# Reordering the attention pipeline across TensorE, ScalarE and VectorE: scores issued a group ahead, exponentials interleaved with evictions, rank reads split from slot computation

A Trainium2 kernel in raw Bass, reviewed for correctness before it was run.

## The reference

~~~python
import numpy as np
import jax
import jax.numpy as jnp
def _softmax(x, axis=-1):
    return jax.nn.softmax(x, axis=axis)
def _gelu(x):
    return jax.nn.gelu(x, approximate=True)
def _silu(x):
    return jax.nn.silu(x)
def _sigmoid(x):
    return jax.nn.sigmoid(x)
def _layernorm(x, axis=-1, eps=1e-05):
    m = jnp.mean(x, axis=axis, keepdims=True)
    v = jnp.var(x, axis=axis, keepdims=True)
    return (x - m) / jnp.sqrt(v + eps)
def _scatter_add(tgt, idx, src, axis=0):
    return tgt.at[idx].add(src)
def _segment_sum(src, seg, n):
    return jax.ops.segment_sum(src, seg, n)
kernel_name = 'mk_lm_tower_d1_tok_ids1024_r4_ae537c'
def setup_inputs(seed: int=0):
    np.random.seed(seed)
    _w = jnp.asarray
    def _rec_inputs():
        import jax
        import jax.numpy as jnp
        _rk = jax.random.key(seed)
        x = jax.random.randint(jax.random.fold_in(_rk, 1), (2, 2048), 0, 64, jnp.int32)
        return x
    x = _rec_inputs()
    def _L0_tok_setup():
        import jax, jax.numpy as jnp
        import numpy as np
        N_FFT = 64
        HOP = 64
        NUM_FREQ = N_FFT // 2 + 1
        def _stft_mag(sig, window):
            L = sig.shape[1]
            pad = N_FFT // 2
            x = jnp.pad(sig, ((0, 0), (pad, pad)), mode='reflect')
            n_frames = 1 + L // HOP
            idx = jnp.arange(n_frames)[:, None] * HOP + jnp.arange(N_FFT)[None, :]
            frames = x[:, idx] * window
            spec = jnp.fft.rfft(frames, axis=-1)
            r, im = (spec.real, spec.imag)
            m2 = r * r + im * im
            mag = jnp.where(m2 == 0, 0.0, jnp.sqrt(jnp.where(m2 == 0, 1.0, m2)))
            return (mag, n_frames)
        def _linear_interp_last(feat, out_len):
            in_len = feat.shape[-1]
            coord = jnp.clip((jnp.arange(out_len) + 0.5) * (in_len / out_len) - 0.5, 0.0, in_len - 1.0)
            i0 = jnp.floor(coord).astype(jnp.int32)
            i1 = jnp.minimum(i0 + 1, in_len - 1)
            w = (coord - i0).astype(feat.dtype)
            return feat[..., i0] * (1.0 - w) + feat[..., i1] * w
        key = jax.random.key(seed)
        k0, k1, k2 = jax.random.split(key, 3)
        B, L, V, d_model = (2, 256, 64, 256)
        d_emb = int(d_model * 0.7)
        d_stft = d_model - d_emb
        input_ids = jax.random.randint(k0, (B, L), 0, V)
        emb_table = jax.random.normal(k1, (V, d_emb), jnp.float32) * 0.02
        proj_w = jax.random.normal(k2, (d_stft, V * NUM_FREQ), jnp.float32) * 0.02
        proj_b = jnp.zeros((d_stft,), jnp.float32)
        n = jnp.arange(N_FFT, dtype=jnp.float32)
        window = 0.5 * (1.0 - jnp.cos(2.0 * jnp.pi * n / N_FFT))
        return {'input_ids': input_ids, 'emb_table': emb_table, 'proj_w': proj_w, 'proj_b': proj_b, 'window': window}
    _L0_tok_all = _L0_tok_setup()
    _L0_tok_in = {k: v for k, v in _L0_tok_all.items() if k in ('emb_table', 'proj_w', 'proj_b', 'window')}
    del _L0_tok_all
    def _L0_attn_setup():
        import jax, jax.numpy as jnp
        import numpy as np
        H = 256
        W_CTX = 2
        def _local_attention(x, Wq, bq, Wk, bk, Wv, bv):
            B, S, Hd = x.shape
            Q = x @ Wq + bq
            K = x @ Wk + bk
            V = x @ Wv + bv
            w = W_CTX
            win = 2 * w + 1
            idx = jnp.arange(S)[:, None] + jnp.arange(-w, w + 1)[None, :]
            valid = (idx >= 0) & (idx < S)
            idx_c = jnp.clip(idx, 0, S - 1)
            Kw = K[:, idx_c]
            Vw = V[:, idx_c]
            scores = jnp.einsum('bsh,bswh->bsw', Q, Kw) / jnp.sqrt(jnp.float32(Hd))
            scores = jnp.where(valid[None], scores, -jnp.inf)
            probs = jax.nn.softmax(scores, axis=-1)
            return jnp.einsum('bsw,bswh->bsh', probs, Vw)
        key = jax.random.key(seed)
        ks = jax.random.split(key, 7)
        B, S = (4, 512)
        sd = 1.0 / np.sqrt(H)
        inp = {'sequence_output': jax.random.normal(ks[0], (B, S, H), dtype=jnp.float32), 'Wq': jax.random.uniform(ks[1], (H, H), jnp.float32, -sd, sd), 'bq': jax.random.uniform(ks[2], (H,), jnp.float32, -sd, sd), 'Wk': jax.random.uniform(ks[3], (H, H), jnp.float32, -sd, sd), 'bk': jax.random.uniform(ks[4], (H,), jnp.float32, -sd, sd), 'Wv': jax.random.uniform(ks[5], (H, H), jnp.float32, -sd, sd), 'bv': jax.random.uniform(ks[6], (H,), jnp.float32, -sd, sd)}
        return inp
    _L0_attn_all = _L0_attn_setup()
    _L0_attn_in = {k: v for k, v in _L0_attn_all.items() if k in ('Wq', 'bq', 'Wk', 'bk', 'Wv', 'bv')}
    del _L0_attn_all
    def _L0_ffn_setup():
        import math
        import jax, jax.numpy as jnp
        import numpy as np
        E = 8
        K = 2
        CF = 1.25
        D = 256
        F = 512
        B, S = (4, 512)
        key = jax.random.key(seed)
        ks = jax.random.split(key, 8)
        sd = 1.0 / math.sqrt(D)
        sf = 1.0 / math.sqrt(F)
        return {'x': jax.random.normal(ks[0], (B, S, D), jnp.float32), 'router_w': jax.random.normal(ks[1], (D, E), jnp.float32) * sd, 'router_b': jnp.zeros((E,), jnp.float32), 'w1': jax.random.normal(ks[2], (E, D, F), jnp.float32) * sd, 'b1': jax.random.normal(ks[3], (E, F), jnp.float32) * 0.01, 'w2': jax.random.normal(ks[4], (E, F, D), jnp.float32) * sf, 'b2': jax.random.normal(ks[5], (E, D), jnp.float32) * 0.01}
    _L0_ffn_all = _L0_ffn_setup()
    _L0_ffn_in = {k: v for k, v in _L0_ffn_all.items() if k in ('router_w', 'router_b', 'w1', 'b1', 'w2', 'b2')}
    del _L0_ffn_all
    return {'x': x, 'L0_tok_emb_table': _L0_tok_in['emb_table'], 'L0_tok_proj_w': _L0_tok_in['proj_w'], 'L0_tok_proj_b': _L0_tok_in['proj_b'], 'L0_tok_window': _L0_tok_in['window'], 'L0_attn_Wq': _L0_attn_in['Wq'], 'L0_attn_bq': _L0_attn_in['bq'], 'L0_attn_Wk': _L0_attn_in['Wk'], 'L0_attn_bk': _L0_attn_in['bk'], 'L0_attn_Wv': _L0_attn_in['Wv'], 'L0_attn_bv': _L0_attn_in['bv'], 'L0_ffn_router_w': _L0_ffn_in['router_w'], 'L0_ffn_router_b': _L0_ffn_in['router_b'], 'L0_ffn_w1': _L0_ffn_in['w1'], 'L0_ffn_b1': _L0_ffn_in['b1'], 'L0_ffn_w2': _L0_ffn_in['w2'], 'L0_ffn_b2': _L0_ffn_in['b2']}
def reference(x, L0_tok_emb_table, L0_tok_proj_w, L0_tok_proj_b, L0_tok_window, L0_attn_Wq, L0_attn_bq, L0_attn_Wk, L0_attn_bk, L0_attn_Wv, L0_attn_bv, L0_ffn_router_w, L0_ffn_router_b, L0_ffn_w1, L0_ffn_b1, L0_ffn_w2, L0_ffn_b2):
    import jax
    import jax.numpy as jnp
    def _L0_tok_ref(input_ids, emb_table, proj_w, proj_b, window):
        import jax, jax.numpy as jnp
        import numpy as np
        N_FFT = 64
        HOP = 64
        NUM_FREQ = N_FFT // 2 + 1
        def _stft_mag(sig, window):
            L = sig.shape[1]
            pad = N_FFT // 2
            x = jnp.pad(sig, ((0, 0), (pad, pad)), mode='reflect')
            n_frames = 1 + L // HOP
            idx = jnp.arange(n_frames)[:, None] * HOP + jnp.arange(N_FFT)[None, :]
            frames = x[:, idx] * window
            spec = jnp.fft.rfft(frames, axis=-1)
            r, im = (spec.real, spec.imag)
            m2 = r * r + im * im
            mag = jnp.where(m2 == 0, 0.0, jnp.sqrt(jnp.where(m2 == 0, 1.0, m2)))
            return (mag, n_frames)
        def _linear_interp_last(feat, out_len):
            in_len = feat.shape[-1]
            coord = jnp.clip((jnp.arange(out_len) + 0.5) * (in_len / out_len) - 0.5, 0.0, in_len - 1.0)
            i0 = jnp.floor(coord).astype(jnp.int32)
            i1 = jnp.minimum(i0 + 1, in_len - 1)
            w = (coord - i0).astype(feat.dtype)
            return feat[..., i0] * (1.0 - w) + feat[..., i1] * w
        B, L = input_ids.shape
        V = emb_table.shape[0]
        word_embeds = emb_table[input_ids]
        sig = jax.nn.one_hot(input_ids, V, dtype=jnp.float32)
        sig = jnp.transpose(sig, (0, 2, 1)).reshape(B * V, L)
        mag, T = _stft_mag(sig, window)
        feat = mag.reshape(B, V, T, NUM_FREQ).transpose(0, 3, 1, 2)
        feat = feat.reshape(B, NUM_FREQ * V, T)
        up = _linear_interp_last(feat, L)
        stft_feat = jnp.transpose(up, (0, 2, 1))
        stft_enc = stft_feat @ proj_w.T + proj_b
        return jnp.concatenate([word_embeds, stft_enc], axis=-1)
    def _L0_attn_ref(sequence_output, Wq, bq, Wk, bk, Wv, bv):
        import jax, jax.numpy as jnp
        import numpy as np
        H = 256
        W_CTX = 2
        def _local_attention(x, Wq, bq, Wk, bk, Wv, bv):
            B, S, Hd = x.shape
            Q = x @ Wq + bq
            K = x @ Wk + bk
            V = x @ Wv + bv
            w = W_CTX
            win = 2 * w + 1
            idx = jnp.arange(S)[:, None] + jnp.arange(-w, w + 1)[None, :]
            valid = (idx >= 0) & (idx < S)
            idx_c = jnp.clip(idx, 0, S - 1)
            Kw = K[:, idx_c]
            Vw = V[:, idx_c]
            scores = jnp.einsum('bsh,bswh->bsw', Q, Kw) / jnp.sqrt(jnp.float32(Hd))
            scores = jnp.where(valid[None], scores, -jnp.inf)
            probs = jax.nn.softmax(scores, axis=-1)
            return jnp.einsum('bsw,bswh->bsh', probs, Vw)
        return _local_attention(sequence_output, Wq, bq, Wk, bk, Wv, bv)
    def _L0_ffn_ref(x, router_w, router_b, w1, b1, w2, b2):
        import math
        import jax, jax.numpy as jnp
        import numpy as np
        E = 8
        K = 2
        CF = 1.25
        D = 256
        F = 512
        B, S = (4, 512)
        b, s, d = x.shape
        xf = x.reshape(-1, d)
        T = b * s
        A = T * K
        cap = max(1, int(math.ceil(CF * A / E)))
        logits = xf @ router_w + router_b
        probs = jax.nn.softmax(logits, axis=-1)
        topk_p, topk_i = jax.lax.top_k(probs, K)
        topk_p = topk_p / jnp.clip(topk_p.sum(-1, keepdims=True), 1e-09)
        a_tok = jnp.repeat(jnp.arange(T), K)
        a_exp = topk_i.reshape(-1)
        a_w = topk_p.reshape(-1)
        order = jnp.argsort(a_exp)
        se, st, sw = (a_exp[order], a_tok[order], a_w[order])
        counts = jnp.bincount(se, length=E)
        starts = jnp.cumsum(counts) - counts
        rank = jnp.arange(A) - starts[se]
        keep = rank < cap
        slot = jnp.where(keep, se * cap + rank, E * cap)
        buf = jnp.zeros((E * cap + 1, d), x.dtype).at[slot].set(xf[st])
        buf = buf[:-1].reshape(E, cap, d)
        h = jax.nn.gelu(jnp.einsum('ecd,edf->ecf', buf, w1) + b1[:, None, :], approximate=False)
        eo = jnp.einsum('ecf,efd->ecd', h, w2) + b2[:, None, :]
        eo_flat = jnp.concatenate([eo.reshape(E * cap, d), jnp.zeros((1, d), x.dtype)], axis=0)
        w = jnp.where(keep, sw, 0.0)[:, None]
        out = jnp.zeros_like(xf).at[st].add(eo_flat[slot] * w)
        return out.reshape(b, s, d)
    h = _L0_tok_ref(x, L0_tok_emb_table, L0_tok_proj_w, L0_tok_proj_b, L0_tok_window)
    h = h + _L0_attn_ref(_layernorm(h, axis=-1), L0_attn_Wq, L0_attn_bq, L0_attn_Wk, L0_attn_bk, L0_attn_Wv, L0_attn_bv)
    h = h + _L0_ffn_ref(_layernorm(h, axis=-1), L0_ffn_router_w, L0_ffn_router_b, L0_ffn_w1, L0_ffn_b1, L0_ffn_w2, L0_ffn_b2)
    return h
_drawn_inputs = setup_inputs
def setup_inputs(seed=0):
    import zlib
    import numpy as np
    out = dict(_drawn_inputs(seed))
    spreads = {'L0_tok_proj_b': (0.0, 0.1), 'L0_ffn_router_b': (0.0, 0.1)}
    factors = {'L0_attn_Wq': 8.0,
     'L0_attn_bq': 38.272,
     'L0_attn_Wk': 8.0,
     'L0_attn_bk': 64.0,
     'L0_ffn_b1': 8.0,
     'L0_ffn_b2': 7.482}
    for name, (base, spread) in spreads.items():
        noise = np.random.default_rng([zlib.crc32(name.encode()), seed]).standard_normal(out[name].shape)
        drawn = base * np.exp(spread * noise) if base else spread * noise
        out[name] = jnp.asarray(drawn.astype(out[name].dtype))
    for name, factor in factors.items():
        out[name] = (out[name] * factor).astype(out[name].dtype)
    return out
~~~

## The kernel before

This version passed the check below.

Parts that the change does not touch are left out, as marked.

~~~python
from contextlib import ExitStack
import numpy as np
import concourse.bass as bass
from concourse import mybir
ALU = mybir.AluOpType
ACT = mybir.ActivationFunctionType
AX = mybir.AxisListType
F32 = mybir.dt.float32
F16 = mybir.dt.float16
BF16 = mybir.dt.bfloat16
I32 = mybir.dt.int32
P = 128
B, L = 2, 2048
TOK = B * L
V, NF, FR = 64, 33, 33
H, DE = 256, 179
DS = H - DE
NFP = 17
KZ = V + FR + 1
GRP, NG = 512, TOK // 512
NT = TOK // P
TPG = GRP // P
WCTX = 2
WIN = GRP + 2 * WCTX
KEYS = P + 2 * WCTX
EVEN = KZ - 2
HW = WIN // 2
OW = H + 8 + 1
E, FF = 8, 512
CAP = 1280
ST = CAP // P
UNIT = 2 * P
UPE = CAP // UNIT
NU = E * UPE
POS = (2 * TOK + E * (UNIT - 1)) // UNIT
BOTH = ((2 * TOK + E * (P - 1)) // P) // 2
SMALL = POS - BOTH
EARLY = 7
EARLY_CHUNKS = 2
RY = 8
AHEAD = 7
BATCH = 4
FT = FF // P
STAGES = 10
EXTRA = 384
KEX = 2 * WCTX
XB = 8
GB = 4
RING = 16
ROW = H + 16
META = E + 1
FAR = 32768.0
CHUNKS = ((0, 2), (2, 2), (4, 2), (6, 2))
EPS = 1e-5
SEGS = 4
SEG = WIN // SEGS
SEG_ROWS = NG // 2 * SEGS
LOW_ON_DVE = (0, 1, 2, 11, 12, 13, 14, 15)
BY_PRODUCT = 2
TINY = 1e-30
FLOOR = -88.0
SEED, SEED_A, SEED_B = 0x5F1FFFF9, 0.703952253, 2.38924456
R_GAIN = 0.375 * SEED_A
DFT_SCALE = 256.0
X_SCALE = 16.0
W_SCALE = 256.0
FRAMES_PER_BANK = 512 // (2 * NFP)
C_DFT = 0
C_IOTA = C_DFT + 4 * NFP
C_PART = C_IOTA + P
C_ID = C_PART + 1
C_TRI = C_ID + P
C_SUM = C_TRI + P
C_ROW97 = C_SUM + 2 * SEG_ROWS - 1
C_TOK = C_ROW97 + KZ
C_PREF = C_TOK + NT
C_BASE = C_PREF + E
C_LIM = C_BASE + E
C_DUMP = C_LIM + E
C_PAD = C_DUMP + 2 * NT
C_BLOCK = C_PAD + ST
C_FULL = C_BLOCK + TPG
C_MORE = C_FULL + NU
C_SOME = C_MORE + NU
C_ROW = C_SOME + NU
C_EXPERT = C_ROW + 1
C_INSIDE = C_EXPERT + 1
NCONST = C_INSIDE + 1
# ... lines 89 to 92 left out
def build(nc, ids_frames, ids_win, window, emb, proj_w, proj_b, wq, wk, wv, bqk, bv, wr, br,
          w1, b1, w2, b2, consts, frames_of, masks, out):
    with ExitStack() as ctx:
        def sb(name, shape, dt=F32):
            return ctx.enter_context(nc.sbuf_tensor(name, shape, dt))
        def sem(name):
            return ctx.enter_context(nc.semaphore(name))
# ... lines 100 to 192 left out
        def route(dims, dt=F32):
# ... lines 194 to 196 left out
            return ap
        lg, ex, c1, p2, c2, far, cell = (route([8, E]) for _ in range(7))
        oh = route([2, 8, E])
        both = route([2, 8, E])
# ... lines 201 to 231 left out
        bank = [ctx.enter_context(nc.psum_tensor(f"bank{i}", [P, 512], F32)) for i in range(8)]
        bank_s = [bank[0], bank[1]]
        at_ = 2 * KEYS + 8 * E
        ranks = bank[1][:, 2 * KEYS:at_]
        totals = bank[1][0:NU, at_:at_ + E]
        flags = bank[1][0:NU, at_ + E:at_ + E + NU]
        listed = bank[1][0:1, at_ + E + NU:at_ + E + 4 * NU]
        assert at_ + E + 4 * NU <= 512
        slot_rows = nc.dram_tensor("slot_rows", [E * CAP + 2 * TOK, ROW], F32, kind="Internal").ap()
        slot_x = slot_rows.bitcast(F16)
        inv_dram = nc.dram_tensor("inv_rows", [NG, WIN], F32, kind="Internal").ap()
# ... lines 243 to 292 left out
        def chunk_tiles(c):
            first, n = CHUNKS[c]
            return range(TPG * first, TPG * (first + n))
        def ended(g):
            return [c for c, (first, n) in enumerate(CHUNKS) if first + n - 1 == g]
        def chunk_of(n):
# ... lines 299 to 310 left out
        def unit_values(engine, column, first):
            turn, last = (0, EARLY) if first < EARLY else (1, min(first + BATCH, POS))
            values = nc.values_load_multi_w_load_instructions(
                table[0:1, turn, column, first:last], engines=[engine],
                min_val=0, max_val=(UNIT * (NU - 1), E - 1)[column],
                skip_runtime_bounds_check_because="the table holds places of a sort of NU units and constants")[1]
            return {first + n: value for n, value in enumerate(values)}
        def new_values(p):
# ... lines 319 to 494 left out
        def _(act):
# ... lines 496 to 541 left out
            pair_high(7)
            def copy_g(g):
                act.wait_ge(g_done, g + 1)
                wait(act, s_done, g)
                nc.scalar.activation(gT, bank[4][0:KZ, :], ACT.Copy).then_inc(g_ready, 1)
            def copy_ut(g):
# ... lines 548 to 551 left out
                nc.scalar.activation(utE, bank[5][0:TPG * KEX, TPG * KZ:(TPG + 1) * KZ],
                                     ACT.Copy).then_inc(ut_ready, 1)
            def exps(g, t):
                if t == 0:
                    wait(act, pt_done, g)
# ... lines 557 to 563 left out
            def rows_high(c, tiles):
                act.wait_ge(r_ready, c + 1)
                act.wait_ge(filled, 16 * (E + 1))
                for n in tiles:
# ... lines 568 to 571 left out
                    nc.scalar.activation(x2[:, n % RING, 0:H], hc[:, n, 0:H], ACT.Copy,
                                         scale=r16[:, n:n + 1]).then_inc(x_hi, 1)
            def residual_rows(g, tiles=range(TPG)):
                wait(act, hout_sent[g % 2], 16 * (g // 2))
                for t in tiles:
                    n = TPG * g + t
                    act.wait_ge(hc_ready, n + 1)
                    nc.scalar.activation(hout[:, g % 2, t, :], hc[:, n, 0:H], ACT.Identity,
                                         bias=hc[:, n, OW - 1:OW]).then_inc(hout_ready, 1)
            def route_halves(c):
                n = len(chunk_tiles(c))
                act.wait_ge(second_ready, c + 1)
                nc.scalar.activation(half[:, 0:n], m2_[:, 0:n], ACT.Tanh, scale=-0.5).then_inc(half_ready, 1)
            def evict(g, t):
                n = TPG * g + t
                act.wait_ge(o_done, n + 1)
                nc.scalar.activation(hc[:, n, :], bank[6 + t % 2][:, 0:OW], ACT.Copy).then_inc(hc_ready, 1)
            def attend(g):
                more, more2 = g + 1 < NG, g + 2 < NG
                act.wait_ge(mix_done, g + 1)
                wait(act, o_done, TPG * g)
                nc.scalar.activation(yT, bank[2][0:KZ, :], ACT.Copy).then_inc(mix_ready, 1)
                if g and more:
                    residual_rows(g - 1, range(2))
                if g <= 2:
                    stages_of_rows(g)
                if not more:
                    for c in ended(g - 2):
                        rows_high(c, chunk_tiles(c)[6:])
                    for t in range(TPG):
                        evict(g, t)
                else:
                    evict(g, 0)
                    if g:
                        residual_rows(g - 1, range(2, 3))
                    evict(g, 1)
                    if g:
                        residual_rows(g - 1, range(3, 4))
                    exps(g + 1, 0)
                    evict(g, 2)
                    exps(g + 1, 1)
                    exps(g + 1, 2)
                    evict(g, 3)
                    exps(g + 1, 3)
                if more:
                    for c in ended(g - 1):
                        route_halves(c)
                if g < 2:
                    pair_high(14 + g)
                if more:
                    for c in ended(g - 1):
                        rows_high(c, chunk_tiles(c)[0:1])
                    for c in ended(g - 2):
                        rows_high(c, chunk_tiles(c)[6:7])
                    copy_ut(g + 1)
                    for c in ended(g - 1):
                        rows_high(c, chunk_tiles(c)[1:3])
                    for c in ended(g - 2):
                        rows_high(c, chunk_tiles(c)[7:])
                    copy_prT(g + 1)
                if not more:
                    residual_rows(g - 1)
                if more2:
                    copy_g(g + 2)
                if more:
                    for c in ended(g - 1):
                        rows_high(c, chunk_tiles(c)[3:6])
                if g == 3:
                    act.wait_ge(ld_b2, 16)
                    nc.scalar.activation(b2s.rearrange("p e c -> p (e c)"), b2s.rearrange("p e c -> p (e c)"),
                                         ACT.Copy, scale=X_SCALE * W_SCALE).then_inc(b2_ready, 1)
                if g == NG - 2:
                    nc.scalar.activation(warm[:, 0:1], epsr[:, :], ACT.Gelu)
            def stages_of_rows(g):
                act.wait_ge(stage_free, pool_lows(2 * E))
                act.wait_ge(stage_free_v, LOW_ON_DVE.index(13 + g) + 1)
            copy_g(0)
            for n in range(8, 11):
                pair_high(n)
            deviations(1)
            nc.scalar.activation(warm[:, 1:2], epsr[:, :], ACT.Exp)
            for t in range(TPG):
                exps(0, t)
            copy_ut(0)
            pair_high(11)
            copy_prT(0)
            copy_g(1)
            pair_high(12)
            pair_high(13)
            for g in range(NG):
                attend(g)
            last = len(CHUNKS) - 1
            def gelu(p, j):
                n = FT * p + j
                act.wait_ge(l1_done, n + 1)
# ... lines 667 to 681 left out
            for p in range(POS):
# ... lines 683 to 685 left out
                for j in range(FT):
# ... lines 687 to 697 left out
                    if (p, j) == (1, 3):
                        residual_rows(NG - 1)
                    for tile in tiles_after(p, j):
                        weighted(*tile)
        @block.vector
        def _(dve):
# ... lines 704 to 801 left out
            def normed_by_product(g):
                for hf, spread in enumerate((bank[2], bank[5])):
                    cols = slice(hf * HW, (hf + 1) * HW)
                    dve.wait_ge(spread_done, 2 * g + hf + 1)
                    nc.vector.tensor_tensor(u[0:KZ - 1, g, cols], zall[0:KZ - 1, g, cols], spread[0:KZ - 1, 0:HW],
# ... lines 807 to 810 left out
                nc.vector.tensor_copy(uE[:, g, :].rearrange("k (t c) -> k t c", c=KEX),
                                      firsts(u[:, g, :])).then_inc(uE_ready, 1)
            def scores(g):
                dve.wait_ge(s_done, g + 1)
                wait(dve, exp_done, TPG * g)
# ... lines 816 to 841 left out
            stt, copy = nc.vector.scalar_tensor_tensor, nc.vector.tensor_copy
            var_steps, rt_steps = [0], [0]
            def var_step(ins):
                ins.then_inc(var_chain, 1)
                var_steps[0] += 1
                return var_steps[0]
            def step(ins):
                ins.then_inc(rt_chain, 1)
                rt_steps[0] += 1
                return rt_steps[0]
            def deviation(c):
                tiles = chunk_tiles(c)
                dve.wait_ge(stats_ready, tiles[-1] + 1)
                at_ = slice(tiles[0], tiles[-1] + 1)
                d, v, hv, r, out_r = gap[:, at_], var2[:, at_], half_v[:, at_], seed[:, at_], r16[:, at_]
                step_ = var_step(tt(d, stats[:, at_, 1], stats[:, at_, 4], ALU.subtract))
                sum_ = var_step(stt(v, stats[:, at_, 2], EPS * H, stats[:, at_, 5], ALU.add, ALU.add))
                dve.wait_ge(var_chain, step_)
                step_ = var_step(stt(d, d, 0.25 / (X_SCALE * R_GAIN) ** 2, d, ALU.mult, ALU.mult))
# ... lines 861 to 883 left out
            def first_choice(c):
                tiles = chunk_tiles(c)
                n, at_ = len(tiles), slice(tiles[0], tiles[-1] + 1)
                l, c_ = lg[:, 0:n, :], c1[:, 0:n, :]
                dve.wait_ge(rt_chain, rt_steps[0]) if rt_steps[0] else None
                done = step(stt(l, hc[:, at_, H:H + E], 1.0 / X_SCALE,
                                r16[:, at_].unsqueeze(2).to_broadcast([P, n, E]), ALU.mult, ALU.mult))
                dve.wait_ge(scattered, 16) if c == 0 else None
                dve.wait_ge(rt_chain, done)
# ... lines 893 to 905 left out
            def second_choice(c):
                tiles = chunk_tiles(c)
                n, at_ = len(tiles), slice(tiles[0], tiles[-1] + 1)
                p_, c_ = p2[:, 0:n, :], c2[:, 0:n, :]
                a, b = oh[:, 0, 0:n, :], oh[:, 1, 0:n, :]
                dve.wait_ge(rt_chain, rt_steps[0])
                wait(dve, half_ready, c)
                done = step(stt(p_, a, 2 * FLOOR, ex[:, 0:n, :], ALU.mult, ALU.add))
                dve.wait_ge(rt_chain, done)
                red(m2_[:, 0:n], p_, AX.X, ALU.max).then_inc(second_ready, 1)
                dve.wait_ge(second_ready, c + 1)
                done = step(tt(c_, p_, over_e(m2_, n), ALU.is_equal))
                dve.wait_ge(rt_chain, done)
                done = step(tt(c_, c_, over_t(C_PREF, n), ALU.mult))
                dve.wait_ge(rt_chain, done)
                done = step(red(k2[:, 0:n], c_, AX.X, ALU.max))
                dve.wait_ge(rt_chain, done)
                done = step(tt(b, c_, over_e(k2, n), ALU.is_equal))
                dve.wait_ge(rt_chain, done)
                tt(counts[:, at_, :], a, b, ALU.add).then_inc(counts_ready, 1)
                step(tt(both[:, 0, 0:n, :], a, b, ALU.subtract))
            def row_weights(c):
                tiles = chunk_tiles(c)
                n = len(tiles)
                at_ = slice(tiles[0], tiles[-1] + 1)
                lean, side = both[:, 0, 0:n, :], both[:, 1, 0:n, :]
                dve.wait_ge(half_ready, c + 1)
                dve.wait_ge(rt_chain, rt_steps[0])
                dve.wait_ge(counts_ready, c + 1)
                done = step(stt(side, lean, 0.5 / (X_SCALE * W_SCALE), over_e(half, n), ALU.mult, ALU.mult))
                dve.wait_ge(filled, 16 * (E + 1))
                if tiles[0] >= RING:
                    for old in sorted({chunk_of(m - RING) for m in tiles}):
                        dve.wait_ge(sent_low[old], 16 * len(chunk_tiles(old)))
                        dve.wait_ge(sent_high[old], 16 * len(chunk_tiles(old)))
                to = tiles[0] % RING
                step(copy(x2i[:, to:to + n, H], con[:, C_TOK + tiles[0]:C_TOK + tiles[0] + n]))
                dve.wait_ge(rt_chain, done)
                done = step(stt(x2w[:, to:to + n, H + 1:H + META], counts[:, at_, :], 0.5 / (X_SCALE * W_SCALE), side,
                                ALU.mult, ALU.add))
                dve.wait_ge(rt_chain, done)
            def places(c):
                tiles = chunk_tiles(c)
                n, at_ = len(tiles), slice(tiles[0], tiles[-1] + 1)
                rank = ranks[:, 0:n * E].rearrange("p (t e) -> p t e", e=E)
                f, w_ = far[:, 0:n, :], cell[:, 0:n, :]
                dve.wait_ge(ranks_done, c + 1)
                done = step(tt(f, rank, over_t(C_LIM, n), ALU.is_ge))
                dve.wait_ge(rt_chain, done)
                stt(w_, f, FAR, rank, ALU.mult, ALU.add).then_inc(ranks_read, 1)
                dve.wait_ge(ranks_read, c + 1)
                done = step(tt(both[:, :, 0:n, :], oh[:, :, 0:n, :],
                               w_.unsqueeze(1).to_broadcast([P, 2, n, E]), ALU.mult))
                dve.wait_ge(rt_chain, done)
                done = step(red(picked[:, :, 0:n], both[:, :, 0:n, :], AX.X, ALU.add))
                dve.wait_ge(rt_chain, done)
                step(tt(ordered[:, 0, 0:n], picked[:, 0, 0:n], picked[:, 1, 0:n], ALU.min))
                done = step(tt(ordered[:, 1, 0:n], picked[:, 0, 0:n], picked[:, 1, 0:n], ALU.max))
                dve.wait_ge(rt_chain, done)
                dump = con[:, C_DUMP:C_DUMP + 2 * NT].rearrange("p (s t) -> p s t", s=2)
                tt(slots[:, :, at_], ordered[:, :, 0:n], dump[:, :, at_], ALU.min).then_inc(slots_ready, 1)
                dve.wait_ge(slots_ready, c + 1)
                if c + 1 < len(CHUNKS):
                    done = step(red(newly, counts[:, at_, :].rearrange("p t e -> p e t"), AX.X, ALU.add))
                    dve.wait_ge(rt_chain, done)
                    done = step(tt(before[:, :], before[:, :], newly, ALU.add))
                    dve.wait_ge(rt_chain, done)
                    copy(before_b[:, :], before[:, :]).then_inc(before_ready, 1)
                    dve.wait_ge(before_ready, c + 1)
            diagonal = con[0:NU, C_ID:C_ID + NU]
            def own_key(keys, to):
                done = step(tt(under, keys, diagonal, ALU.mult))
                dve.wait_ge(rt_chain, done)
                done = step(red(to, under, AX.X, ALU.add))
                dve.wait_ge(rt_chain, done)
            def rank_keys():
                step(tt(under, key, mine.to_broadcast([NU, NU]), ALU.is_lt))
                done = step(tt(run_under, key, run_key.to_broadcast([NU, NU]), ALU.is_lt))
                dve.wait_ge(rt_chain, done)
                step(red(place, under, AX.X, ALU.add))
                done = step(red(run_place, run_under, AX.X, ALU.add))
                dve.wait_ge(rt_chain, done)
            def of_units(column):
# ... lines 989 to 1004 left out
            def small_ones():
# ... lines 1006 to 1009 left out
                dve.wait_ge(totals_read, 2)
                dve.wait_ge(rt_chain, rt_steps[0])
                done = step(tt(under, under, run_under, ALU.add))
                dve.wait_ge(rt_chain, done)
# ... lines 1014 to 1018 left out
            def order_late():
# ... lines 1020 to 1041 left out
                dve.wait_ge(rt_chain, done)
                done = step(tt(due_late, due, due_late, ALU.min))
                dve.wait_ge(rt_chain, done)
                step(stt(due, due, -16.0 * SMALL, due_late, ALU.add, ALU.max))
                dve.wait_ge(rt_chain, rt_steps[0])
                tt(turns, con[0:NU, C_IOTA + 1:C_IOTA + 1 + NU], place.to_broadcast([NU, NU]),
                   ALU.is_equal).then_inc(order_ready, 1)
            def copy_table(turn):
                dve.wait_ge(listed_done, turn + 1)
                if turn == 0:
                    step(copy(early_key, flags))
                copy(table[0:1, turn, :, :].rearrange("o c u -> o (c u)"), listed).then_inc(table_ready, 1)
            def rows_low(c, tiles):
                for n in tiles:
                    dve.wait_ge(x_hi, n + 1)
                    row = x2[:, n % RING, :]
                    stt(row[:, H:2 * H], hc[:, n, 0:H], r16[:, n:n + 1], row[:, 0:H],
                        ALU.mult, ALU.subtract).then_inc(x_lo, 1)
            def attend(g):
                more, more2 = g + 1 < NG, g + 2 < NG
                if more:
                    scores(g + 1)
                if more2:
                    normed(g + 2)
                for c in ended(g - 1):
                    second_choice(c)
                for c in ended(g - 2):
                    rows_low(c, chunk_tiles(c)[4:6])
                spreads(g, range(2))
                if more:
                    probs(g + 1)
                spreads(g, range(2, TPG))
                if more:
                    last_keys(g + 1)
                if g < 2:
                    pair_low(14 + g)
                for c in ended(g - 1):
                    row_weights(c)
                    rows_low(c, chunk_tiles(c)[:4])
                    if g == 6:
                        copy_table(0)
                    places(c)
                for c in ended(g - 2):
                    rows_low(c, chunk_tiles(c)[6:])
                if g == 5:
                    order_early()
                for c in ended(g):
                    deviation(c)
                    first_choice(c)
            normed_by_product(0)
            times_z(4)
            times_z(5)
            times_z(6)
            normed_by_product(1)
            dve.wait_ge(ld_mask, 16)
            scores(0)
            times_z(7)
            invert(1)
            probs(0)
            dve.wait_ge(v_done, 1)
            centre(tb, bank[2][0:KZ, :].rearrange("p (b c) -> p b c", b=B), 2, v_chain, tb_centred)
            last_keys(0)
            pair_low(11)
            dve.wait_ge(tvT_done, 1)
            nc.vector.tensor_copy(tvT[:, :, :, :].rearrange("p k b z -> p (k b z)"),
                                  bank[5][:, 0:2 * B * KZ]).then_inc(tvT_ready, 1)
            dve.wait_ge(lr_done, 1)
            for n, dst in enumerate((ta, tb)):
                nc.vector.tensor_copy(dst[:, :, H:H + E],
                                      bank[6][0:KZ, n * B * E:(n + 1) * B * E].rearrange(
                                          "p (b e) -> p b e", b=B)).then_inc(tabs_ready, 1)
            pair_low(12)
            pair_low(13)
            for g in range(NG - 1):
                attend(g)
            last = len(CHUNKS) - 1
            expert = {}
            def pair(p, j):
                n = FT * p + j
                if j == 0:
                    wait(dve, y_done, tile_number(p - 1, 0) if p > 1 else 0)
                dve.wait_ge(gelu_done, n + 1)
                cols = slice(0, rows_of(p))
                ts(hT[:, p % 2, 0, j, cols], gel[:, n % GB, cols], X_SCALE, None, ALU.mult).then_inc(hi_ready, 1)
                dve.wait_ge(hi_ready, n + 1)
                stt(hT[:, p % 2, 1, j, cols], gel[:, n % GB, cols], X_SCALE, hT[:, p % 2, 0, j, cols],
                    ALU.mult, ALU.subtract).then_inc(lo_ready, 1)
            def biased(p, s):
                dve.wait_ge(y_scaled, tile_number(p, s) + 1)
                stt(y[:, p % RY, s, :], b2s[:, bass.ds(expert[p], 1), :].rearrange("p e c -> p (e c)"),
                    metaf[:, p, s, 1:META][:, bass.ds(expert[p], 1)], y[:, p % RY, s, :],
                    ALU.mult, ALU.add).then_inc(y_ready, 1)
            rows_low(last - 1, chunk_tiles(last - 1)[4:])
            dve.wait_ge(table_ready, 1)
            expert.update(unit_values(mybir.EngineType.DVE, 1, 0))
            spreads(NG - 1, range(TPG))
            deviation(last)
            pair(0, 0)
            first_choice(last)
            pair(0, 1)
            second_choice(last)
            pair(0, 2)
            pair(0, 3)
            row_weights(last)
            dve.wait_ge(totals_done, 2)
            places(last)
            dve.wait_ge(b2_ready, 1)
            for p in range(1, POS):
                if new_values(p):
                    dve.wait_ge(table_ready, 2)
                    expert.update(unit_values(mybir.EngineType.DVE, 1, p))
                for j in range(FT):
                    pair(p, j)
                    if (p, j) == (1, 0):
                        rows_low(last, chunk_tiles(last)[:2])
                    if (p, j) == (1, 1):
                        rows_low(last, chunk_tiles(last)[2:4])
                    if (p, j) == (1, 3):
                        rows_low(last, chunk_tiles(last)[4:])
                    if (p, j) == (2, 0):
                        small_ones()
                    if (p, j) == (2, 2):
                        order_late()
                    if (p, j) == (3, 2):
                        copy_table(1)
                    for tile in tiles_after(p, j):
                        biased(*tile)
        @block.tensor
        def _(pe):
            mm = nc.tensor.matmul
            pe.wait_ge(wd_ready, 2)
            for c, (first, n) in enumerate(chunks):
                pe.wait_ge(oh_ready, c + 1)
                for f in range(n):
                    for par in range(2):
                        last = mm(dft_bank[c][64 * par:64 * par + 64, f * 2 * NFP:(f + 1) * 2 * NFP],
                                  onehot[:, first + f, :], wd16[:, par, :], start=True, stop=True)
# ... lines 1179 to 1195 left out
            for kt in range(2):
                for b in range(B):
                    at_ = (kt * B + b) * KZ
                    last = nc.tensor.transpose(bank[4][:, at_:at_ + KZ], ta[:, b, kt * P:(kt + 1) * P],
                                               ident[0:KZ, 0:KZ])
            last.then_inc(tcT_done, 1)
# ... lines 1202 to 1220 left out
            def sums(g):
                half, row = g // (NG // 2), g % (NG // 2) * SEGS
                pe.wait_ge(zm_ready, 2 * (g + 1))
                for n in range(SEGS):
                    at_ = C_SUM + SEG_ROWS - 1 - row - n
                    last = mm(bank[2 + half][0:SEG_ROWS, 0:SEG], con[0:KZ, at_:at_ + SEG_ROWS],
                              (zm, zm_odd)[g % 2][:, n // 2, n % 2 * SEG:(n % 2 + 1) * SEG],
                              start=(row + n == 0), stop=(row + n == SEG_ROWS - 1))
# ... lines 1229 to 1238 left out
            def turn_values():
                pe.wait_ge(tb_centred, 2)
                pe.wait_ge(ut_ready, 2)
                for kt in range(2):
                    for b in range(B):
                        at_ = (kt * B + b) * KZ
                        last = nc.tensor.transpose(bank[5][:, at_:at_ + KZ], tb[:, b, kt * P:(kt + 1) * P],
                                                   ident[0:KZ, 0:KZ])
                last.then_inc(tvT_done, 1)
            def router_tables():
                pe.wait_ge(tvT_ready, 1)
                for n, src in enumerate((tcT, tvT)):
                    for b in range(B):
                        at_ = (n * B + b) * E
                        for kt in range(2):
                            last = mm(bank[6][0:KZ, at_:at_ + E], src[:, kt, b, :], wr_s[:, kt, :],
                                      start=(kt == 0), stop=(kt == 1))
                last.then_inc(lr_done, 1)
# ... lines 1257 to 1289 left out
            mz(5)
            def table_times_u(g):
                pe.wait_ge(u_ready, g + 1)
                pe.wait_ge(u_half, min(g + 1, BY_PRODUCT))
# ... lines 1294 to 1296 left out
                mm(bank[4][0:KZ, :], ball[:, g // (NG // B), :], u[:, g % 2, WCTX:WCTX + GRP], start=True, stop=True).then_inc(g_done, 1)
            def scores(g):
                pe.wait_ge(g_ready, g + 1)
                wait(pe, masked, TPG * g)
                if g == NG - 1:
                    pe.wait_ge(totals_read, 1)
                if g == 0:
                    pe.wait_ge(zm_ready, 14)
                for c in ended(g - 3):
                    pe.wait_ge(ranks_read, c + 1)
                for t in range(TPG):
                    last = mm(bank_s[t // 2][:, (t % 2) * KEYS:(t % 2 + 1) * KEYS], gT[:, t * P:(t + 1) * P],
                              u[:, g % 2, t * P:t * P + KEYS], start=True, stop=True)
                last.then_inc(s_done, 1)
            def turn_u(g):
                wait(pe, ut_ready, 2 * g)
                pe.wait_ge(u_ready, max(g + 1, BY_PRODUCT))
# ... lines 1314 to 1317 left out
                nc.tensor.transpose(bank[5][0:TPG * KEX, TPG * KZ:(TPG + 1) * KZ], uE[:, g % 2, :],
                                    ident[0:KZ, 0:KZ]).then_inc(ut_done, 1)
            def turn_probs(g):
                pe.wait_ge(probs_ready, 2 * (g + 1))
                if g == 0:
# ... lines 1323 to 1366 left out
                       cells[:, t:t + 1, :].to_broadcast([P, n - 1 - t, E]), start=False, stop=False)
                mm(ranks[:, 0:n * E].rearrange("p (t e) -> p t e", e=E), ones_b[0:1, :],
                   base_b[0:1, :].unsqueeze(1).to_broadcast([1, n, E]), start=False, stop=True).then_inc(ranks_done, 1)
            expert = {}
            def count_early():
                pe.wait_ge(before_ready, EARLY_CHUNKS)
                pe.wait_ge(masked, TPG * (NG - 1))
                mm(totals, ones_b[:, 0:NU], before_b[:, :], start=True, stop=True).then_inc(totals_done, 1)
            def count_late():
                tiles = chunk_tiles(len(CHUNKS) - 1)
                pe.wait_ge(counts_ready, len(CHUNKS))
                mm(totals, ones_b[:, 0:NU], before_b[:, :], start=True, stop=False)
                for n in tiles:
                    last = mm(totals, ones_b[:, 0:NU], counts[:, n, :], start=False, stop=(n == tiles[-1]))
                last.then_inc(totals_done, 1)
            def count_ahead():
                pe.wait_ge(ahead_ready, 1)
                pe.wait_ge(ranks_read, len(CHUNKS))
                mm(flags, ones_b[0:NU, 0:NU], ahead_b[:, :], start=True, stop=True).then_inc(ahead_counted, 1)
            def list_units(turn):
                pe.wait_ge(order_ready, turn + 1)
                pe.wait_ge(ranks_read, 2 if turn == 0 else len(CHUNKS))
                if turn == 0:
                    mm(flags, early_sign[:, :], con[0:NU, C_ID:C_ID + NU], start=True, stop=True)
                for n, column in enumerate((con[0:NU, C_ROW:C_ROW + 1], con[0:NU, C_EXPERT:C_EXPERT + 1], due[:, :])):
                    last = mm(listed[:, n * NU:(n + 1) * NU], column, turns[:, :], start=True, stop=True)
                last.then_inc(listed_done, 1)
            def attend(g):
                more, more2 = g + 1 < NG, g + 2 < NG
                if g:
                    mix(g)
                if more:
                    scores(g + 1)
                residual(g, range(TPG - 1))
                if not more:
                    pe.wait_ge(table_ready, 1)
                    expert.update(unit_values(mybir.EngineType.PE, 1, 0))
                residual(g, range(TPG - 1, TPG))
                for c in ended(g - 1):
                    rank(c)
                if g == 5:
                    count_early()
                if g == 6:
                    list_units(0)
                if more:
                    turn_u(g + 1)
                    turn_probs(g + 1)
                if more2:
                    table_times_u(g + 2)
            table_times_u(0)
            mz(6)
            sums(4)
            spread_product(1)
            scores(0)
            sums(5)
            mz(7)
            sums(6)
            sums(7)
            turn_u(0)
            table_times_u(1)
            values()
            turn_probs(0)
            turn_values()
            mix(0)
            router_tables()
            for g in range(NG):
                attend(g)
            def layer1(p, j):
                n = FT * p + j
                if j == 0:
                    pe.wait_ge(landed[p % XB], 16 * (p // XB + 1))
                wait(pe, gelu_done, n - 2)
                for kt in range(2):
                    for wp, xp in ((0, 0), (0, 1), (1, 0)):
                        last = mm(bank[(0, 2, 3)[n % 3]][:, 0:rows_of(p)],
                                  w1s[:, wp, bass.ds(expert[p], 1), kt, j * P:(j + 1) * P].rearrange("p e c -> p (e c)"),
                                  xT[p % XB][:, 2 * xp + kt, 0:rows_of(p)],
                                  start=(kt == 0 and wp == 0 and xp == 0), stop=(kt == 1 and wp == 1))
                last.then_inc(l1_done, 1)
            def layer2(p, s):
                n = tile_number(p, s)
                pe.wait_ge(lo_ready, FT * (p + 1))
                wait(pe, y_scaled, n - 3)
                for f in range(FT):
                    for hp, wp in ((0, 0), (0, 1), (1, 0)):
                        last = mm(bank[4 + n % 4][:, 0:H], hT[:, p % 2, hp, f, s * P:(s + 1) * P],
                                  w2s[:, wp, bass.ds(expert[p], 1), f, :].rearrange("p e c -> p (e c)"),
                                  start=(f == 0 and hp == 0 and wp == 0), stop=(f == FT - 1 and hp == 1))
                last.then_inc(y_done, 1)
            wait_weights(pe)
            pe.wait_ge(hc_ready, NT)
            for p in range(POS):
                if p and new_values(p):
                    pe.wait_ge(table_ready, 2)
                    expert.update(unit_values(mybir.EngineType.PE, 1, p))
                for j in range(FT):
# ... lines 1463 to 1472 left out
def constants():
# ... lines 1474 to 1484 left out
    con[:, C_DFT:C_DFT + 4 * NFP] = np.tile(dft.reshape(V, -1), (2, 1))
# ... lines 1486 to 1529 left out
def kernel(**inputs):
# ... lines 1531 to 1536 left out
    ids_frames = np.ascontiguousarray(
        np.tile(np.stack([padded[:, f * V:f * V + V] for f in range(FR)], 1).reshape(B * FR, V).T, (2, 1)))
# ... lines 1539 to 1546 left out
    arrays = {
        "ids_frames": ids_frames, "ids_win": ids_win, "window": np.tile(a["L0_tok_window"].reshape(V, 1), (2, 1)),
# ... lines 1549 to 1555 left out
    aps = [nc.dram_tensor(name, v.shape, mybir.dt.from_np(v.dtype), kind="ExternalInput").ap()
           for name, v in arrays.items()]
    out = nc.dram_tensor("out", (NT + ST, P, H), F32, kind="ExternalOutput").ap()
# ... lines 1559 to 1562 left out
~~~

## The change

The change shortens the dependency loop between groups. TensorE now issues the scores of group g+2 at the end of group g, turns `u` before the residual matmuls, and starts the next table product between them. ScalarE alternates one exponential with one eviction and copies `gT` straight afterwards. VectorE reads the ranks out of PSUM early, in a new `read_ranks`, so that bank 1 is free sooner for the next scores. The last group's scores stay late because bank 1 holds the early totals until they are read.

~~~diff
--- before.py
+++ after.py
@@ -600,20 +600,15 @@
                         rows_high(c, chunk_tiles(c)[6:])
                     for t in range(TPG):
                         evict(g, t)
                 else:
-                    evict(g, 0)
+                    for t in range(TPG):
+                        exps(g + 1, t)
+                        evict(g, t)
+                    if more2:
+                        copy_g(g + 2)
                     if g:
-                        residual_rows(g - 1, range(2, 3))
-                    evict(g, 1)
-                    if g:
-                        residual_rows(g - 1, range(3, 4))
-                    exps(g + 1, 0)
-                    evict(g, 2)
-                    exps(g + 1, 1)
-                    exps(g + 1, 2)
-                    evict(g, 3)
-                    exps(g + 1, 3)
+                        residual_rows(g - 1, range(2, TPG))
                 if more:
                     for c in ended(g - 1):
                         route_halves(c)
                 if g < 2:
@@ -630,10 +625,8 @@
                         rows_high(c, chunk_tiles(c)[7:])
                     copy_prT(g + 1)
                 if not more:
                     residual_rows(g - 1)
-                if more2:
-                    copy_g(g + 2)
                 if more:
                     for c in ended(g - 1):
                         rows_high(c, chunk_tiles(c)[3:6])
                 if g == 3:
@@ -943,18 +936,22 @@
                 dve.wait_ge(rt_chain, done)
                 done = step(stt(x2w[:, to:to + n, H + 1:H + META], counts[:, at_, :], 0.5 / (X_SCALE * W_SCALE), side,
                                 ALU.mult, ALU.add))
                 dve.wait_ge(rt_chain, done)
-            def places(c):
-                tiles = chunk_tiles(c)
-                n, at_ = len(tiles), slice(tiles[0], tiles[-1] + 1)
+            def read_ranks(c):
+                n = len(chunk_tiles(c))
                 rank = ranks[:, 0:n * E].rearrange("p (t e) -> p t e", e=E)
                 f, w_ = far[:, 0:n, :], cell[:, 0:n, :]
                 dve.wait_ge(ranks_done, c + 1)
                 done = step(tt(f, rank, over_t(C_LIM, n), ALU.is_ge))
                 dve.wait_ge(rt_chain, done)
                 stt(w_, f, FAR, rank, ALU.mult, ALU.add).then_inc(ranks_read, 1)
+            def places(c):
+                tiles = chunk_tiles(c)
+                n, at_ = len(tiles), slice(tiles[0], tiles[-1] + 1)
+                w_ = cell[:, 0:n, :]
                 dve.wait_ge(ranks_read, c + 1)
+                dve.wait_ge(rt_chain, rt_steps[0])
                 done = step(tt(both[:, :, 0:n, :], oh[:, :, 0:n, :],
                                w_.unsqueeze(1).to_broadcast([P, 2, n, E]), ALU.mult))
                 dve.wait_ge(rt_chain, done)
                 done = step(red(picked[:, :, 0:n], both[:, :, 0:n, :], AX.X, ALU.add))
@@ -1069,19 +1066,22 @@
                     rows_low(c, chunk_tiles(c)[4:6])
                 spreads(g, range(2))
                 if more:
                     probs(g + 1)
+                for c in ended(g - 1):
+                    read_ranks(c)
                 spreads(g, range(2, TPG))
                 if more:
                     last_keys(g + 1)
+                for c in ended(g - 1):
+                    row_weights(c)
+                    places(c)
                 if g < 2:
                     pair_low(14 + g)
                 for c in ended(g - 1):
-                    row_weights(c)
                     rows_low(c, chunk_tiles(c)[:4])
                     if g == 6:
                         copy_table(0)
-                    places(c)
                 for c in ended(g - 2):
                     rows_low(c, chunk_tiles(c)[6:])
                 if g == 5:
                     order_early()
@@ -1143,8 +1143,9 @@
             pair(0, 2)
             pair(0, 3)
             row_weights(last)
             dve.wait_ge(totals_done, 2)
+            read_ranks(last)
             places(last)
             dve.wait_ge(b2_ready, 1)
             for p in range(1, POS):
                 if new_values(p):
@@ -1394,26 +1395,29 @@
             def attend(g):
                 more, more2 = g + 1 < NG, g + 2 < NG
                 if g:
                     mix(g)
+                if g + 1 == NG - 1:
+                    scores(g + 1)
                 if more:
-                    scores(g + 1)
+                    turn_u(g + 1)
                 residual(g, range(TPG - 1))
+                if more2:
+                    table_times_u(g + 2)
                 if not more:
                     pe.wait_ge(table_ready, 1)
                     expert.update(unit_values(mybir.EngineType.PE, 1, 0))
                 residual(g, range(TPG - 1, TPG))
                 for c in ended(g - 1):
                     rank(c)
+                if more:
+                    turn_probs(g + 1)
                 if g == 5:
                     count_early()
                 if g == 6:
                     list_units(0)
-                if more:
-                    turn_u(g + 1)
-                    turn_probs(g + 1)
-                if more2:
-                    table_times_u(g + 2)
+                if g + 2 < NG - 1:
+                    scores(g + 2)
             table_times_u(0)
             mz(6)
             sums(4)
             spread_product(1)
@@ -1427,8 +1431,9 @@
             values()
             turn_probs(0)
             turn_values()
             mix(0)
+            scores(1)
             router_tables()
             for g in range(NG):
                 attend(g)
             def layer1(p, j):
~~~

## The check

The check is the build for the chip, then a run in the instruction-level simulator with its race detector on. The run must end, and the outputs must be finite and agree with the reference within bounds. The ways it can end:

A. it passes
B. a data race: two accesses to the same memory (SBUF, PSUM or DRAM) that nothing orders, a PSUM bank conflict among them
C. a semaphore race: a wait that different increments can meet, or an increment or clear that is not ordered with a wait and can change what the wait sees
D. deadlock or hang: instructions wait on each other for ever, whether the build finds the cycle, the simulator stops, or the run times out
E. NaN or inf turns up in an output or on the way
F. wrong values: finite, but they differ from the reference by more than the check allows
G. a read of memory that was never written or still holds another tile's data, or an access out of bounds
H. the build refuses the kernel: no space, an operand or instruction that the hardware rules do not allow, or a check of the builder such as low-precision accumulation
I. the chip stops the program with an error

## The review, before the run

**Each group is scored once.** `scores(0)` and `scores(1)` run in the prologue. `attend(0)` to `attend(4)` issue scores 2 to 6 under `g + 2 < NG - 1`. `attend(5)` issues none, and `attend(6)` issues scores 7 under `g + 1 == NG - 1`. The order of `s_done` is kept.

**Deadlock.**
- `exps(g+1, 0)` now precedes `evict(g, 0)`, and PE needs that eviction to reuse banks 6 and 7. The exponential needs DVE's masking of scores g+1. Those scores were issued in `attend(g-1)`, in the prologue for g=0, or before the residuals for g=6. No cycle forms.
- `copy_g(g+2)` needs `g_done` of g+3 and `s_done` of g+2. `table_times_u(g+2)` sits before the last residual, and scores g+1 are already issued.
- `table_times_u(g+2)` needs `normed(g+2)`. DVE runs that right after `scores(g+1)`, before it waits on any rank.
- `scores(7)` waits for `totals_read` of 1. `count_early` in `attend(5)` and `order_early` at the end of DVE's `attend(5)` supply it, and neither needs scores 7.
- `read_ranks(c)` waits for `rank(c)`. That needs `counts_ready`, which `second_choice(c)` raises earlier in DVE order.
- `rows_low` still follows ScalarE's `rows_high` of the same or an earlier trip.

**Buffers.**
- `gT`: `wait(act, s_done, g)` still covers the previous reader.
- `u[:, g % 2]`: scores g, `turn_u(g)` and the product for g all precede scores g+1 on PE, and DVE waits for that `s_done` before `normed(g+2)`.
- Bank 4: scores g+1 wait for the `copy_g(g+1)` that frees it, and they precede `table_times_u(g+2)`.
- Bank 5: the earlier `turn_u(g+1)` keeps `wait(pe, ut_ready, 2 * g)`. In the first trip `router_tables` has already waited for `tvT_ready`.
- `both`: `places` overwrites it after `row_weights`, and the new `dve.wait_ge(rt_chain, rt_steps[0])` orders the two. `cell` is guarded by `ranks_read`.

**Bank 1 against ranks.** Rank 0 is written in `attend(2)` and rank 1 in `attend(4)`. Scores 4 and 6 now follow in those same trips. `for c in ended(g - 3): pe.wait_ge(ranks_read, c + 1)` yields 1 and 2 for them, which is exactly right. `count_early` waits for `before_ready` of 2, which follows `places(1)`.

**Least trusted place: `list_units(0)` in `attend(6)`.** It writes `flags` and `listed` into bank 1 after waiting only for `ranks_read` of 2.
- Before the change, DVE read rank 2 after `copy_table(0)`, so it could not meet these writes.
- Now `read_ranks(2)` runs before `copy_table(0)` and raises `ranks_read` to 3, a value `list_units(0)` does not wait for. The Trainium skill's "PSUM — Partial Sum Buffer" says disjoint columns of one bank and quadrant still collide.
- What appears to save it is `turn_probs(7)`, which now precedes `list_units(0)` on PE. It must have the last keys as well as the main probabilities, and `last_keys(7)` follows `read_ranks(2)` on the in-order Vector queue. PE therefore passes after the rank read has finished.
- The order is indirect. It rests on lines of `turn_probs` and `last_keys` that are not shown, and on the detector crediting in-order completion. A wait for 3 would be explicit.

**Second doubt.** The PSUM home of the transposed last keys is not shown. If it were the spare columns of bank 0, scores g+2 would now write that bank while `last_keys(g+1)` reads it. The prologue rules out bank 4, and bank 5 lacks the columns.

**Counts and numerics.** `rt_steps` grows in emission order and the same arithmetic runs. `read_ranks(last)` precedes `places(last)`, and `places` no longer needs `f` or `rank`. Shapes and dtypes are unchanged.

A 67%, B 21%, C 2%, D 5%, E 1%, F 2%, G 1%, H 1%, I 0%.

Forecast: A

## The result

The version failed with a data race.

~~~text
PsumBankConflict: PSUM bank conflict (core 0): PE WRITE(bank1) and the earlier DVE READ(bank1) both use PSUM bank 1, partitions 0-31, and nothing orders them: the earlier instruction is DVE instruction #348 and engine PE is only synchronized with DVE instructions through #346. Two engines may not access one 2048-byte PSUM bank within the same 32-partition quadrant at the same time, reads included and whether or not their bytes overlap (here partitions 0-127 on DVE and 0-39 on PE): the bank is one single-ported RAM per partition and the hardware does not arbitrate. On trn2 the NEFF runs to completion and NRT reports TRAINIUM_NC_ERROR_TYPE_PSUM_COLLISION (NRT_EXEC_COMPLETED_WITH_ERR, code 1004), a colliding read can return corrupted data and a colliding Activation or DVE write is mostly dropped; measured for every pairing of a PE write, an Activation read or write and a DVE read or write in one block, clean across quadrants and across banks. Order the two with a semaphore wait, or put them on different banks. (neuron-cc's scheduler fences such pairs, in a pass concourse does not run; Tile serializes the accesses to each PSUM bank.)
Prior Instruction I-5152 : DVE TensorScalarPtr wait:S[rt_chain]>=73 out=[dt.float32@reg_r_set+384:[[896, 128], [1, 64]]] in=[dt.float32@reg_r_set+320:[[896, 128], [1, 64]], 32768, dt.float32@bank1_set+264:[[512, 128], [1, 64]]] op0=AluOpType.mult reverse0=False op1=AluOpType.add reverse1=False apply_transpose=False is_tensor_scalar_addr=False is_scalar_tensor_tensor=True is_tensor_tensor_scan=False negate_second_output=False  update:S[ranks_read]++1
Current Instruction I-7701 :  PE Matmult wait:S[ranks_read]>=2 out=[dt.float32@bank1_set+336:[[512, 40], [1, 40]]] in=[dt.float32@con_set+197:[[839, 40], [1, 40]], dt.float32@early_sign_set:[[40, 40], [1, 40]]] start_tensor_calc=True stop_tensor_calc=True tile_size=(64, 64) tile_position=(0, 0) 
~~~

## The repair

A later version passed the same check. Against the failing version:

~~~diff
--- before.py
+++ after.py
@@ -1380,19 +1380,19 @@
                 for n in tiles:
                     last = mm(totals, ones_b[:, 0:NU], counts[:, n, :], start=False, stop=(n == tiles[-1]))
                 last.then_inc(totals_done, 1)
             def count_ahead():
                 pe.wait_ge(ahead_ready, 1)
                 pe.wait_ge(ranks_read, len(CHUNKS))
                 mm(flags, ones_b[0:NU, 0:NU], ahead_b[:, :], start=True, stop=True).then_inc(ahead_counted, 1)
             def list_units(turn):
                 pe.wait_ge(order_ready, turn + 1)
-                pe.wait_ge(ranks_read, 2 if turn == 0 else len(CHUNKS))
+                pe.wait_ge(ranks_read, 3 if turn == 0 else len(CHUNKS))
                 if turn == 0:
                     mm(flags, early_sign[:, :], con[0:NU, C_ID:C_ID + NU], start=True, stop=True)
                 for n, column in enumerate((con[0:NU, C_ROW:C_ROW + 1], con[0:NU, C_EXPERT:C_EXPERT + 1], due[:, :])):
                     last = mm(listed[:, n * NU:(n + 1) * NU], column, turns[:, :], start=True, stop=True)
                 last.then_inc(listed_done, 1)
             def attend(g):
                 more, more2 = g + 1 < NG, g + 2 < NG
                 if g:
                     mix(g)
~~~

## Why

**The fault.** `list_units(0)` on TensorE writes PSUM bank 1 while a VectorE read of that bank may still be in flight. Its guard, `pe.wait_ge(ranks_read, 2 if turn == 0 else len(CHUNKS))`, stopped one read short once the change moved that read.

**Identifying the two instructions.**
- `KEYS` is 132, so `ranks` starts at column 264 and covers 8 tiles by 8 experts, 64 columns. The prior instruction reads `bank1_set+264` over `[1, 64]` with the constant 32768 (`FAR`) and updates `ranks_read`. It is `stt(w_, f, FAR, rank, ALU.mult, ALU.add).then_inc(ranks_read, 1)`.
- `at_` is 264 + 64 = 328, so `totals` starts at 328 and `flags` at 336. The current instruction writes `bank1_set+336` over 40 columns, with `early_sign` as an operand and a wait of `ranks_read` for 2. It is the first matmul of `list_units(0)`.

**The trip.** The chunks end at groups 1, 3, 5 and 7. `attend(6)` therefore handles `ended(5)`, which is chunk 2. The reads of chunks 0 and 1 have brought `ranks_read` to 2. The read of chunk 2 makes it 3, and the wait for 2 says nothing about it.

**Before the change.** In `attend(6)` VectorE ran `copy_table(0)` and then `places(2)`, which held the rank read. `copy_table(0)` begins with `dve.wait_ge(listed_done, turn + 1)`, and `listed_done` comes from the last matmul of `list_units(0)`. The read followed the writes, so a wait for 2 was right. A wait for 3 would have closed a cycle there: TensorE would need the read, and VectorE would need `listed_done` before reaching it (not run).

**After the change.** `read_ranks(2)` stands straight after `probs(7)`, well ahead of `copy_table(0)`. The `listed_done` wait no longer precedes the read, and nothing replaced it.

The candidate that the review relied on is `turn_probs(7)`, now ahead of `list_units(0)` on TensorE. Its printed wait is `pe.wait_ge(probs_ready, 2 * (g + 1))`. The message says TensorE is synchronized with VectorE only through #346, while the read is #348. `read_ranks` emits two compute instructions, the `is_ge` comparison and the `stt`. That fits #347 and #348, with #346 as the end of `probs(7)`. Had `turn_probs(7)` waited on anything in `last_keys(7)`, the synchronized number would lie past #348.

**The repair.** The one changed line raises the wait to 3 for turn 0. It is a cure: the increment sits on the reading `stt` itself. That `stt` waits on `rt_chain` for the `is_ge` read before it, so both reads of chunk 2 are finished. The remaining matmuls of `list_units(0)`, into `listed`, come later in the same TensorE queue and are covered too.

It does not bring that cycle back, because `read_ranks(2)` now precedes `copy_table(0)` on VectorE, and `rank(2)`, which raises `ranks_done`, precedes `list_units(0)` on TensorE. The repaired version passed, so the other reorderings of the change needed no correction under this check.

**What is not settled.** The bodies of `probs` and `last_keys` and most of `turn_probs` are left out. That #346 is the last instruction of `probs(7)` is inferred from the numbering. The message also does not show how far apart the two accesses fall in time.

## On a chip

Yes, it could do harm: nothing orders the read and the write, and the Trainium skill's "PSUM — Partial Sum Buffer" says that two engines on one bank and quadrant at the same time raise a collision with status 1004, mostly with wrong data for the reader, even at disjoint columns. Corrupted ranks could give rows wrong slots. Whether the two would in fact overlap in a given run on a chip is not shown.

## The review in hindsight

The review named the cause exactly. It picked `list_units(0)` in `attend(6)` as the least trusted place, counted that the read of chunk 2 makes `ranks_read` 3 against a wait for 2, cited the bank rule, and proposed the wait that became the repair. It still forecast A and gave B 21%.

The step that went wrong is "What appears to save it is `turn_probs(7)`" together with "It must have the last keys as well as the main probabilities". It was assumed that `turn_probs` waits on something raised in `last_keys(7)`. The only printed wait there is `pe.wait_ge(probs_ready, 2 * (g + 1))`, and no printed line shows `probs_ready` raised after `read_ranks(2)`, so the visible lines alone order nothing after the read. The lines that could have confirmed or refuted the assumption are left out, and the review said so.

What the printed code did show is that the old protection, `copy_table(0)` ahead of the read, was gone and that the wait for 2 had not been touched. No printed line closed the suspicion. The other doubt, about the PSUM home of the transposed last keys, did not come up in the run.

## What to carry to other kernels

When a PSUM read is moved earlier in an engine's queue, look for every wait that used to stand ahead of it and ask which writer that wait kept apart from the read. A semaphore count chosen for the old order can be one short in the new one, so recount it for the exact trip. Check whole banks, because disjoint columns of one bank and quadrant still conflict. If only an indirect chain through another buffer seems to order two accesses, put the wait on the increment of the last reading instruction itself, and check that the new wait closes no cycle.
